# A change to a kernel

A Trainium2 kernel in Tile. Each change is traced through the code before it is run; then its result is given, and at the end why.

## The inputs

From the reference program:

~~~python
kernel_name = 'mk_conv_attn_hybrid_d4_conv_nchw96_3f3673'
~~~

The reference program's inputs, by name, type and shape:

~~~text
x: float32 [4, 96, 64, 64]
L0_conv_Win: float32 [192, 96]
L0_conv_conv_w: float32 [192, 1, 3, 3]
L0_conv_conv_b: float32 [192]
L0_conv_sel_w: float32 [4, 38, 192]
L0_conv_dt_w: float32 [4, 192, 6]
L0_conv_dt_b: float32 [4, 192]
L0_conv_A_logs: float32 [768, 16]
L0_conv_Ds: float32 [768]
L0_conv_ln_g: float32 [192]
L0_conv_ln_b: float32 [192]
L0_conv_Wout: float32 [96, 192]
L1_conv_w1: float32 [576, 96]
L1_conv_g1: float32 [576]
L1_conv_b1: float32 [576]
L1_conv_m1: float32 [576]
L1_conv_v1: float32 [576]
L1_conv_wd: float32 [576, 1, 3, 3]
L1_conv_gd: float32 [576]
L1_conv_bd: float32 [576]
L1_conv_md: float32 [576]
L1_conv_vd: float32 [576]
L1_conv_w2: float32 [96, 576]
L1_conv_g2: float32 [96]
L1_conv_b2: float32 [96]
L1_conv_m2: float32 [96]
L1_conv_v2: float32 [96]
L2_attn_w1: float32 [192, 96]
L2_attn_bn1_gamma: float32 [192]
L2_attn_bn1_beta: float32 [192]
L2_attn_bn1_mean: float32 [192]
L2_attn_bn1_var: float32 [192]
L2_attn_r: float32 [192, 192]
L2_attn_i: float32 [192, 192]
L2_attn_rb: float32 [192]
L2_attn_ib: float32 [192]
L2_attn_w2: float32 [96, 192]
L2_attn_bn2_gamma: float32 [96]
L2_attn_bn2_beta: float32 [96]
L2_attn_bn2_mean: float32 [96]
L2_attn_bn2_var: float32 [96]
L2_ffn_W1: float32 [384, 96]
L2_ffn_b1: float32 [384]
L2_ffn_W2: float32 [96, 384]
L2_ffn_b2: float32 [96]
L3_attn_Wqkv: float32 [96, 288]
L3_attn_bqkv: float32 [288]
L3_attn_Wff: float32 [96, 96]
L3_attn_bff: float32 [96]
L3_ffn_W1: float32 [384, 96]
L3_ffn_b1: float32 [384]
L3_ffn_W2: float32 [96, 384]
L3_ffn_b2: float32 [96]
~~~

## The kernel

This version passes the check below. Parts that the changes do not touch are left out, as marked.

~~~python
# ... lines 1 to 4 stand in the diff
from concourse import mybir
from concourse._compat import with_exitstack
F32 = mybir.dt.float32
F16 = mybir.dt.float16
F8 = mybir.dt.float8e5
AF = mybir.ActivationFunctionType
ALU = mybir.AluOpType
AX = mybir.AxisListType
PSUM = bass.MemoryType.PSUM
B, C, H, W = 4, 96, 64, 64
L = H * W
K, NS, R, DI = 4, 16, 6, 192
# ... lines 17 to 19 left out
CH = 512
NCH = L // CH
RPC = CH // W
NTOK = L // 128
NI, NJ = DI // 32, NS // 4
ROWB = 256
KORDER = (0, 1, 3, 2)
SCAN = {"rep_d": 3, "rep_g": 3, "rep_BC": 5, "db": 3, "hc": 5}
POOL_C = (1, 3, 6, 8, 10)
# ... lines 29 to 36 stand in the diff
COLS = [
    ("convb_a", 1), ("convb_b", 1), ("ds_a", 4), ("ds_b", 4), ("one", 1),
    ("lng_a", 1), ("lng_b", 1), ("lnb_a", 1), ("lnb_b", 1),
    ("gd", 5), ("bd", 5), ("md", 5), ("vd", 5),
    ("g2", 1), ("b2", 1), ("m2", 1), ("v2", 1),
    ("bn2_g", 1), ("bn2_b", 1), ("bn2_m", 1), ("bn2_v", 1),
    ("f2_b1", 3), ("f2_b2", 1), ("f3_b1", 3), ("f3_b2", 1), ("bff", 1),
]
PREP = [("alog", 96), ("wd", 6 * NG)]
ROWS = [
    ("convw", 9 * DI), ("g1", HID), ("b1", HID), ("m1", HID), ("v1", HID), ("g2", C), ("v2", C),
    ("bn1_g", DI), ("bn1_b", DI), ("bn1_m", DI), ("bn1_v", DI), ("bn2_g", C), ("bn2_v", C),
    ("rd", DI), ("id", DI),
]
CST = [
    ("ident", 128), ("two", 128), ("cen_a", ROWB), ("cen_b", ROWB), ("stack", 32), ("diag", 32), ("grp", C), ("mean_a", C), ("mean_b", C),
    ("cen", 128), ("mean", 128), ("r1", 128), ("r2", 128), ("mask", C),
]
def _offsets(fields):
    at, out = 0, {}
    for name, n in fields:
        out[name] = slice(at, at + n)
# ... lines 59 to 65 left out
def hybrid_kernel(ctx: ExitStack, tc: tile.TileContext, a: dict):
    pe, ac, dv = ((lambda us, banks=0, ind=False, e=e: (e, us, banks, ind)) for e in ("pe", "act", "dve"))
    wait = lambda n: ("wait", n, 0, False)
    nc = tc.nc
    mm = nc.tensor.matmul
    act = nc.scalar.activation
    load = nc.sync.dma_start
# ... lines 73 to 79 left out
    alone = []
# ... lines 81 to 83 left out
    def bank(tag="mm", turn=True):
        if alone and tag == "mm" and turn:
            tag = turns(alone)
        if tag == "mm":
            held_banks[0] += 1
        return psum.tile([128, CH], F32, name=f"ps_{tag}", tag=tag, bufs=BANKS[tag])
    held_banks, freed = [0], [0]
    def free(n=1):
        held_banks[0] -= n
# ... lines 93 to 97 left out
    def const(name, rows=slice(0, 128)):
        return cst[rows, CS[name]]
    def col(name, i=0, rows=slice(0, 128)):
        at = COL[name].start + i
# ... lines 102 to 123 left out
    def big(name):
        return bp.tile([128, 6144], F32, name=name, tag="big", bufs=2)
# ... lines 126 to 128 left out
    def tmp(name, shape=(128, CH), dtype=F32):
        if alone and dtype == F32:
            tag = turns(spare)
            if tag in SCAN:
                return pair(tag)[:, 0, : shape[1]]
        return bp.tile(list(shape), dtype, name=name, tag="tmp", bufs=TMP)
    def arrival(name):
        return bp.tile([128, CH], F32, name=name, tag="in", bufs=IN)
    def images(name, shape, zero=None, sets=2):
# ... lines 138 to 147 left out
    d_y = [images(f"y{k}_", [NCH, 256, CH]) for k in range(K)]
    d_yt = images("yt_", [NCH, DI, CH])
    d_skip = images("skip_", [NCH, DI, CH], sets=B)
    d_x1 = images("x1_", [128, H + 2, W + 2], lambda t: store(t, a["padded"]))
# ... lines 152 to 154 left out
    def split(t):
        return t.rearrange("p (a b) -> p a b", a=RPC)
# ... lines 157 to 167 left out
    skips = small.tile([128, 2, 128], F32, name="skips")
    w1 = small.tile([128, HID], F32, name="w1")
# ... lines 170 to 186 left out
    def scratch(t):
        at = 0
        def take(parts, *shape):
# ... lines 190 to 195 left out
    def first_weights():
        take = scratch(big("weights"))
# ... lines 198 to 204 left out
        nc.vector.tensor_copy(ident16, const("ident", slice(0, C))[:, :C])
# ... lines 206 to 213 left out
        nc.vector.tensor_scalar(skips[:, 0], const("ident"), ds_a, None, ALU.mult)
        nc.vector.tensor_scalar(skips[:, 1], const("two"), ds_b, None, ALU.mult)
    def later_weights():
        for t, n in ((w1, "w1_t"), (w2, "w2_t"), (wkv, "wkv"), (wq, "wq_t"), (wff, "wff"), (wa2, "wa2_t")):
            load(t, a[n])
        take = scratch(big("weights"))
# ... lines 220 to 225 left out
        yield wait(4)
# ... lines 227 to 235 left out
        for wc, lo in ((wc_a, 0), (wc_b, 128)):
# ... lines 237 to 261 left out
        take = scratch(big("weights"))
# ... lines 263 to 271 left out
        for at in (0, 1):
            load(rib[64 * at : 64 * at + 1], a["rib"][at : at + 1])
        yield wait(4)
        n = 2 * NG
        dg = take(128, n, 32)
        for part in range(3):
# ... lines 278 to 283 left out
            yield wait(1)
            store(diags[:, n * part : n * part + n, :], dg)
            yield wait(2)
# ... lines 287 to 302 left out
        for at in (0, 1):
            nc.vector.tensor_scalar(rib[64 * at : 64 * at + 1], rib[64 * at : 64 * at + 1], 64.0, None, ALU.mult)
        take = scratch(big("weights"))
        floats = []
        for n in ("f2", "f3"):
            w1f, w2f = take(128, FF), take(128, 3, C)
            load(w1f, a[f"{n}_w1_t"])
            load(w2f, a[f"{n}_w2_t"])
            floats.append((w1f, w2f))
        yield wait(3)
        for n, (w1f, w2f), (wq1, wq2, bq) in zip(("f2", "f3"), floats, ffn):
            yield dv(1.5)
# ... lines 315 to 322 left out
    def later(out, t):
        to_store.append((out, t))
    def flush():
        while to_store:
            store(*to_store.pop(0))
    def ahead(n, first, items):
        items, got = list(items), []
        for i, item in enumerate(items):
# ... lines 331 to 336 stand in the diff
        load(t, a["x"][b][:, chunk(c)])
        return t
    def arriving(b):
        return ahead(2, lambda c: fetch_image(b, c, arrival), range(NCH))
    def group_norm(b, chunks):
        st = tmp("st")[:C, : NCH * nc.vector.BN_STATS_DIM].rearrange("p (c s) -> p c s", c=NCH)
        for c, t in chunks:
            if c == 0:
                yield wait(2)
            yield dv(0.7)
            nc.vector.bn_stats(st[:, c, :], t)
        mv = bp.tile([C, 2], F32, name="gn_mv", bufs=1)
        yield dv(0.2)
        nc.vector.bn_aggr(mv, st.rearrange("p c s -> p (c s)"))
        grp = const("grp", slice(0, C))
        gm = norms_of[b] = small.tile([C, 4], F32, name=f"gn{b}")
        yield pe(0.3, 1)
        p = bank()
        mm(p[:C, 0:1], lhsT=grp, rhs=mv[:, 0:1], start=True, stop=True)
        yield dv(0.4)
        nc.vector.tensor_copy(gm[:, 0:1], p[:C, 0:1])
        free()
        nc.vector.tensor_sub(gm[:, 1:2], mv[:, 0:1], gm[:, 0:1])
        nc.vector.scalar_tensor_tensor(gm[:, 1:2], gm[:, 1:2], gm[:, 1:2], mv[:, 1:2], ALU.mult, ALU.add)
        yield pe(0.3, 1)
        p = bank()
# ... lines 363 to 368 left out
    def normalised(b, chunks, there):
        for c, t in chunks:
            if c == 0 and b > 0:
                yield wait(2)
# ... lines 373 to 376 left out
    def input_conv(b, u, c, there, done):
        while not there.issuperset(range(min(c + 3, NCH))):
            yield wait(1)
# ... lines 380 to 383 left out
        for e in (0, 1):
            for t in range(9):
                yield pe(0.9, int(t == 0), True)
                if t == 0:
                    p = bank()
                mm(p, lhsT=taps[:, t, 0:128], rhs=window(t, c + e), start=t == 0, stop=t == 8)
            yield ac(0.6)
            act(ua[:, chunk(c + e)], p, AF.Identity, bias=col("convb_a"))
            free()
        for t in range(9):
            yield pe(0.9, int(t == 0), True)
            if t == 0:
                p = bank()
            for e in (0, 1):
                mm(p[64 * e : 64 * e + 64], lhsT=taps[:, t, 128:DI], rhs=window(t, c + e), start=t == 0, stop=t == 8)
        for e in (0, 1):
            for dup in (0, 64):
                yield ac(0.6)
                act(ub[dup : dup + 64, chunk(c + e)], p[64 * e : 64 * e + 64], AF.Identity,
                    bias=col("convb_b", rows=slice(64 * e, 64 * e + 64)))
        free()
        yield ac(4.8)
        with tc.high_priority():
            cs = slice(c * CH, (c + 2) * CH)
            act(ua[:, cs], ua[:, cs], AF.Silu)
            last = act(ub[:, cs], ub[:, cs], AF.Silu)
            with tc.issue_after(last.ins) if clock[0] < 0 else nullcontext():
                nc.scalar.preload_act_table_set("natural_log_exp_and_others")
        for e in (c, c + 1):
            later(d_skip[b][e][:128], ua[:, chunk(e)])
            later(d_skip[b][e][128:], ub[:64, chunk(e)])
# ... lines 415 to 422 stand in the diff
        mm(p, lhsT=sel[:, o, 0, :], rhs=view(ua, o, c), start=True, stop=False)
        mm(p, lhsT=sel[:, o, 1, :], rhs=view(ub, o, c), start=False, stop=True)
        yield ac(0.7)
        xd = tmp("xd")
        act(xd, p, AF.Identity, bias=col("one"))
        free()
        for e in (0, 1):
            later(d_bc[o + 2 * e][i][c], xd[64 * e : 64 * e + 2 * NS])
        for part in range(3):
            yield pe(0.9, 1, part > 0)
            p = bank()
            if part < 2:
                mm(p, lhsT=dtw[:, o + 2 * part, 0:128], rhs=xd, start=True, stop=True)
                at = [(slice(0, 128), o + 2 * part, slice(0, 128))]
            else:
                for e in (0, 1):
                    mm(p[64 * e : 64 * e + 64], lhsT=dtw[:, o + 2 * e, 128:DI], rhs=xd, start=True, stop=True)
                at = [(slice(64 * e, 64 * e + 64), o + 2 * e, slice(128, DI)) for e in (0, 1)]
            yield ac(0.65)
            z = tmp("z")
            act(z, p, AF.Abs)
            yield ac(0.65)
            act(z, z, AF.Exp, scale=-1.0)
            yield ac(0.65)
            act(z, z, AF.Ln, bias=1.0)
            yield dv(0.7)
            nc.vector.scalar_tensor_tensor(p, p, 0.0, z, ALU.max, ALU.add)
            yield dv(0.85)
            g = tmp("g")
# ... lines 452 to 458 stand in the diff
                later(d_delta[k][i][c][ch], z[rows])
        traced[b].add((o, c))
    def turn(b):
        im = b % 2
        while scanned[b] < 3 * NCH:
            yield wait(1)
        parts = [big("ya"), big("yb")]
        for lo in (0, 128):
# ... lines 467 to 529 stand in the diff
    def output_norm(b, c, x, y):
        im = b % 2
        q = []
        for lo in (0, 128):
            yield pe(1.8, 1, lo > 0)
            p = bank()
            mm(p, lhsT=const("cen_a")[:, lo : lo + 128], rhs=y[0], start=True, stop=False)
            mm(p, lhsT=const("cen_b")[:, lo : lo + 128], rhs=y[1], start=False, stop=True)
            yield ac(0.7)
            s = tmp("sq")
            act(s, p, AF.Square)
            free()
            q.append(s)
        yield pe(1.8, 1)
        v = bank()
        mm(v[:C], lhsT=const("mean_a"), rhs=q[0], start=True, stop=False)
        mm(v[:C], lhsT=const("mean_b"), rhs=q[1], start=False, stop=True)
        yield ac(1.3)
        r = q[0]
        rsqrt(r[:C], v[:C])
        free()
        yield pe(1.8, 1, True)
        po = bank()
        mm(po[:C], lhsT=wc_a, rhs=y[0], start=True, stop=False)
        mm(po[:C], lhsT=wc_b, rhs=y[1], start=False, stop=True)
        yield dv(0.7)
        nc.vector.tensor_mul(po[:C], r[:C], po[:C])
        yield dv(0.75)
        nc.vector.scalar_tensor_tensor(x[:C], po[:C], wout_bias, x[:C], ALU.add, ALU.add)
        free()
# ... lines 560 to 568 stand in the diff
            ring = held["h"][:, : 8 * 8 * (W + 2)].rearrange("p (s r w) -> p s r w", s=8, r=8)
            held["wd"] = held["w"][:, : 6 * NG * 32].rearrange("p (g o x m) -> p g o x m", g=NG, o=2, x=3)
            held["ring"] = ring
            at = [(held["h"], 8 * 8 * (W + 2) + n * CH) for n in range(3)]
            at += [(held["w"], 6 * NG * 32 + 18 * (W + 2) + n * CH) for n in range(2)]
            held["spare"] = [t[:, lo : lo + CH] for t, lo in at]
# ... lines 575 to 620 stand in the diff
                po = bank()
                for q in range(NQ):
                    if q == NQ - 1:
                        yield pe(1.8)
                    mm(po[:C], lhsT=w2[:, q, :], rhs=h2[2 * q + out], start=q == 0, stop=False)
                mm(po[:C], lhsT=w2[:, NQ + out, :], rhs=h2[2 * NQ], start=False, stop=True)
                for half in (0, 1):
                    yield dv(0.6)
                    nc.vector.scalar_tensor_tensor(
                        o[half].rearrange("p (r o w) -> p r o w", o=2, w=W)[:C, :, out, :],
                        split(po[:C])[:, 4 * half : 4 * half + 4, :], t2,
# ... lines 632 to 645 stand in the diff
            for _ in range(NCH):
                while not to_norm:
# ... lines 648 to 654 stand in the diff
        mm(p, lhsT=const("cen", slice(0, x.shape[0])), rhs=x, start=True, stop=True)
        yield ac(0.7)
        r = tmp("r")
        act(r, p, AF.Square)
        yield pe(0.9, 1)
        v = bank()
        mm(v, lhsT=const("mean"), rhs=r, start=True, stop=True)
        yield ac(1.3)
        rsqrt(r, v)
        free()
        yield dv(0.85)
        if out.dtype == F8:
            nc.vector.tensor_tensor(out, r, p, ALU.mult, saturate=False)
        else:
            nc.vector.tensor_mul(out, split(r[:rows]), split(p[:rows]))
        free()
    def feed_forward(x, weights):
        wq1, wq2, bq = weights
        xq = tmp("xq", (128, CH), F8)
        yield from layer_norm(x[:C], xq)
        hq = tmp("hq", (128, 3, CH), F8)
        for m in range(3):
            yield pe(0.5, 1, m > 0)
            p = bank()
            mm(p, lhsT=wq1[:, m * 128 : (m + 1) * 128], rhs=xq, start=True, stop=True)
            yield ac(0.65)
# ... lines 681 to 684 left out
            act(acc, acc, AF.Relu, bias=bq[:, m : m + 1])
            yield ac(0.65)
            nc.scalar.activation(hq[:, m, :], acc, AF.Copy, saturate=False)
        yield pe(1.4, 1)
        p = bank()
        for m in range(3):
            mm(p[:C], lhsT=wq2[:, m, :], rhs=hq[:, m, :], start=m == 0, stop=m == 2)
        yield ac(0.65)
        acc = tmp("acc16", (128, CH), F16)
        nc.scalar.copy(acc[:C], p[:C])
        free()
        yield ac(0.65)
        act(acc[:C], acc[:C], AF.Identity, bias=bq[:C, 3:4])
        yield pe(1.4, 1)
        p = bank()
        mm(p[:C], lhsT=ident16, rhs=acc[:C], start=True, stop=False)
        mm(p[:C], lhsT=const("ident", slice(0, C))[:, :C], rhs=x[:C], start=False, stop=True)
        yield ac(0.65)
        nc.scalar.copy(x[:C], p[:C])
        free()
    def load_x(src, c):
        x = arrival("xc")
        load(x[:C], src[:C, chunk(c)])
        return x
    def spectral(b, hh):
        im = b % 2
# ... lines 711 to 787 stand in the diff
    halves_of = {}
    def layers_2_and_3(b):
        im = b % 2
        small_sums = {}
        def layer_2(c):
            x, first = load_x(d_x2[im], c), load_x(d_half[im], c)
            yield wait(3)
            yield pe(2.7, 1)
            p = bank()
            mm(p[:C], lhsT=wa2[:C, 0, :], rhs=first[:C], start=True, stop=False)
            mm(p[:C], lhsT=wa2[:, 1, :], rhs=halves_of[b][:, chunk(c)], start=False, stop=False)
            mm(p[:C], lhsT=const("ident", slice(0, C))[:, :C], rhs=x[:C], start=False, stop=True)
            yield ac(0.65)
            act(x[:C], p[:C], AF.Identity, bias=ta2)
            free()
            yield from feed_forward(x, ffn[0])
            later(d_x4[im][:C, chunk(c)], x[:C])
            yield from layer_norm(x[:C], xn_rows(c, C), C)
            kv = [tmp("kv"), tmp("kv")]
            for half, t in enumerate(kv):
                yield pe(0.9, 1, half > 0)
                p = bank()
# ... lines 810 to 818 left out
            for n in range(4):
                of = kv[n // 2][:, 2 * C * (n % 2) : 2 * C * (n % 2) + 2 * C]
# ... lines 821 to 828 left out
        def product():
            vk = small_sums["vk"]
            yield dv(0.2)
            nc.vector.tensor_mul(vk, vk, const("mask", slice(0, C)))
            yield pe(0.3, 1)
            p = bank()
            mm(p[:C, :C], lhsT=vk, rhs=wff, start=True, stop=True)
            yield dv(0.2)
            m1 = tmp("m1")[:C, :C]
            nc.vector.tensor_copy(m1, p[:C, :C])
            free()
            yield pe(0.3, 1)
            p = bank()
            mm(p[: C + 1, :C], lhsT=wq, rhs=m1, start=True, stop=True)
            yield dv(0.2)
            nc.vector.tensor_copy(m2[: C + 1], p[: C + 1, :C])
            free()
        def layer_3(c):
            x = load_x(d_x4[im], c)
            yield wait(3)
            yield pe(1.8, 1)
            p = bank()
            mm(p[:C], lhsT=m2, rhs=xn_rows(c), start=True, stop=False)
            mm(p[:C], lhsT=const("ident", slice(0, C))[:, :C], rhs=x[:C], start=False, stop=True)
            yield ac(0.65)
            act(x[:C], p[:C], AF.Identity, bias=col("bff", rows=slice(0, C)))
            free()
            yield from feed_forward(x, ffn[1])
            later(a["out"][b][:, chunk(c)], x[:C])
        return [
            Stage("spectral", 1, spectral(b, 0)),
# ... lines 860 to 866 stand in the diff
        def memory():
            u.extend([big("ua")[:, :L], big("ub")[:, :L]])
            if b > 0:
                yield from normalised(b, arriving(b), there)
                return
            chunks = [(c, fetch_image(b, c, tmp)) for c in range(NCH)]
            load(cst[:, CS["grp"]], a["cst"][:, CS["grp"]])
            load(cols, a["cols"])
            first_weights()
            yield from group_norm(b, chunks)
            yield from normalised(b, chunks, there)
        streams = [memory()]
        for c in range(0, NCH, 2):
            streams.append(input_conv(b, u, c, there, done))
# ... lines 881 to 892 stand in the diff
        out += middle(0) + layers_2_and_3(0) + front(3)
        for b in (1, 2):
            out += middle(b) + layers_2_and_3(b)
        return out
    def scans(stages):
        steps = []
        for b in range(B):
            for k in KORDER:
                for n in range(NCH):
                    steps.append({"b": b, "k": k, "c": NCH - 1 - n if k >= 2 else n, "n": n, "BC": {}, "d": {}, "g": {}})
        units = []
        for number, step in enumerate(steps):
            step["at"] = number % (K * NCH)
            u = 0
            for which, chans in enumerate(PASSES):
                for j in range(NJ):
                    for i in chans:
                        units.append({"step": step, "number": number, "u": u, "j": j, "i": i, "pass": which,
                                      "pool": u in POOL_C})
                        u += 1
        def load_states(step, j):
            t = pair("rep_BC")
            of = d_bc[step["k"]][step["b"] % 3][step["c"], 8 * j : 8 * j + 8].rearrange("(s e) l -> s (e l)", e=2)
            load(t.rearrange("p e l -> p (e l)"), of.unsqueeze(0).to_broadcast([32, 4, 2 * CH]))
            step["BC"][j] = t
        def load_channels(step, i, name):
            t = pair(f"rep_{name}")
            of = (d_delta if name == "d" else d_du)[step["k"]][step["b"] % 3][step["c"], 64 * i : 64 * i + 64]
# ... lines 921 to 929 left out
        def fetch(step, what):
            for name, i in what:
                if name == "BC":
                    load_states(step, i)
                else:
                    load_channels(step, i, name)
        both = lambda t: t.unsqueeze(1).to_broadcast([128, 2, CH])
        def inputs(x):
            x["db"] = pair("db")
            nc.gpsimd.tensor_mul(x["db"], x["step"]["g"][x["i"]], both(x["step"]["BC"][x["j"]][:, 0]))
        def decays(x, last):
            x["da"] = []
            for e in (0, 1):
                if last is not None:
                    keep(last, e)
                av = (x["step"]["k"] * NI + 2 * x["i"] + e) * NJ + x["j"]
                x["da"].append(bank("da"))
                act(x["da"][e], x["step"]["d"][x["i"]][:, e], AF.Exp, scale=aneg[:, av : av + 1])
        def states(x):
            step, u = x["step"], x["u"]
            order = slice(None, None, -1) if step["k"] >= 2 else slice(None)
            x["hc"] = pair("hc")
            x["h"] = [x["hc"][:, e] for e in (0, 1)] if x["pool"] else x["da"]
            for e in (0, 1):
                start = 0.0 if step["n"] == 0 else steps[x["number"] - 1]["last"][:, 2 * u + e : 2 * u + e + 1]
                nc.vector.tensor_tensor_scan(
                    x["h"][e][:, order], x["da"][e][:, order], x["db"][:, e, order], start, ALU.mult, ALU.add
                )
                if not x["pool"]:
                    x["made"] = nc.vector.tensor_mul(x["hc"][:, e], x["h"][e], x["step"]["BC"][x["j"]][:, 1])
        def keep(x, e):
            step, u = x["step"], x["u"]
            if step["n"] < NCH - 1:
                if "last" not in step:
                    step["last"] = sp.tile([128, NI * NJ], F32, name="state")
                end = 0 if step["k"] >= 2 else CH - 1
# ... lines 966 to 979 stand in the diff
            if first:
                step["y"] = bank("y")
            y = step["y"]
            made = None
            for m in (1, 0):
                x = group[m]
                for e in (1, 0):
                    q = 2 * m + e
                    done = mm(y[32 * q : 32 * q + 32], lhsT=const("stack"), rhs=x["hc"][:, e],
                              start=first or (x["pass"] == 0 and x["j"] == 0), stop=last or (x["pass"] == 0 and x["j"] == NJ - 1))
                    if made is None:
                        made = group[0]["made"]
                        tc.add_manual_dep(done.ins, made.ins.name, mybir.DependencyInfo(
                            mybir.DependencyClass.Sync, mybir.DependencyReason.DATA), reason="sums")
            if last:
                yt = sp.tile([128, CH], F32, name="yt")
                nc.scalar.copy(yt, y)
                to = d_y[step["k"]][step["b"] % 2][step["c"]]
                for m in (0, 1):
                    at = 128 * group[0]["pass"] + 64 * m
                    later(to[at : at + 64].rearrange("(p e) l -> e p l", e=2), yt[64 * m : 64 * m + 64])
                if group[0]["pass"] == 1:
# ... lines 1002 to 1007 left out
        for what in LOADS.values():
            fetch(steps[0], what)
        inputs(units[0])
        inputs(units[1])
        decays(units[0], None)
        for slot in range(len(units) + 6):
            clock[0] = slot
            x = units[slot] if slot < len(units) else None
            flush()
            if x is not None:
                if x["u"] == 0:
                    last = len(units) - NCH * PC
                    if slot < last:
                        rate = max(RATE, sum(s.work for s in stages if s not in behind) / (last - slot))
                    else:
                        rate = sum(s.work for s in stages) / (len(units) - slot)
                    if x["number"] > 0:
                        fetch(x["step"], LOADS[PC])
                if x["number"] + 1 < len(steps) and x["u"] in LOADS:
# ... lines 1027 to 1039 stand in the diff
                sums(group)
            for e, (us, most) in SHARE.items():
                room[e] = min(room[e] + us, most)
            tensor[0] = 0.0
            held_banks[0] -= freed[0]
            freed[0] = 0
            owed = min(owed + rate, 8.0)
            while owed > 0.0:
                did = advance(stages)
                if did is None:
# ... lines 1050 to 1052 left out
    clock, tensor = [-1], [0.0]
    room = {e: most for e, (_, most) in SHARE.items()}
    class Stage:
        def __init__(self, name, width, *streams):
            self.name, self.width, self.waiting = name, width, list(streams)
            self.work = WORK[name]
            self.active = []
        def fill(self):
            if to_store:
                return True
            while self.waiting and len(self.active) < self.width:
                stream = {"steps": self.waiting.pop(0), "was": "wait", "at": clock[0]}
                stream["next"] = next(stream["steps"], None)
                if stream["next"] is not None:
                    self.active.append(stream)
            return bool(self.active)
        def step(self, stream):
            engine, us, _, _ = stream["next"]
            stream["was"], stream["next"] = engine, next(stream["steps"], None)
            stream["at"] = clock[0]
            if stream["next"] is None:
                self.active.remove(stream)
            if engine == "wait":
                return 0.0
            self.work = max(self.work - us, 0.0)
            return us
    def fits(stream):
# ... lines 1080 to 1087 stand in the diff
        while stages and not stages[0].fill():
            stages.pop(0)
        if stages:
            banks_left = BANKS["mm"] - held_banks[0]
            for stream in stages[0].active:
                engine, us, banks, _ = stream["next"]
                if banks and banks > banks_left:
                    banks_left = 0
                elif fits(stream):
                    if engine != "wait":
                        room[engine] -= us
                    if engine == "pe":
                        tensor[0] += us
                    return stages[0].step(stream)
        return None
    def force(stages):
        while not stages[0].fill():
            stages.pop(0)
        active = stages[0].active
        flush()
        for n, stream in enumerate(active):
            if not stream["next"][2] or clock[0] < 0 or alone or held_banks[0] + stream["next"][2] <= BANKS["mm"]:
                active.append(active.pop(n))
                stages[0].step(stream)
# ... lines 1112 to 1126 left out
def _constants():
# ... lines 1128 to 1138 left out
    r1 = np.block([[c, -s], [s, c]])
    r2 = np.block([[c, s], [-s, c]])
# ... lines 1141 to 1143 left out
    cst = pack(CS, NCS, {
        "ident": np.eye(128), "two": np.tile(np.eye(64, 128), (2, 1)), "cen_a": wide[:128], "cen_b": wide[128:],
# ... lines 1146 to 1153 left out
    etab = np.concatenate([np.concatenate([c, -s], 2), np.concatenate([s, c], 2)], 0)
    gtab = np.concatenate([c, -s], 0)
# ... lines 1156 to 1165 left out
    def rows128(x, first=0):
# ... lines 1167 to 1210 left out
        at = 64 * (k // 2)
# ... lines 1212 to 1249 left out
~~~

## The check

Each version is built for the chip and then run in the instruction-level simulator with its race detector on. The run must end, and the outputs must be finite and agree with the reference within bounds. A version can fail by a data race, a semaphore race, a deadlock, NaN or inf, wrong values, a read of memory that it has not written, or a refusal by the build. The simulator fills memory that was never written with NaN and refuses most reads of bytes that still belong to an earlier tile. Tile gives a tile its slot at its first write; tiles of one tag take their slots in the order in which the code first writes them, while other ready work may be reordered; a deadlock over slots is found when the kernel is built.

## Change 1, to the kernel above

~~~diff
--- before.py
+++ after.py
@@ -1,4 +1,5 @@
 from contextlib import ExitStack, nullcontext
+from itertools import chain
 import numpy as np
 import concourse.bass as bass
 import concourse.tile as tile
@@ -29,8 +30,8 @@
 TMP, IN = 10, 5
 PC = NI * NJ // 2
 PAIRS = K * NCH * PC
-WORK = {"weights": 47.0, "turn": 40.0, "front": 417.0, "conv": 468.0,
-        "spectral": 111.2, "layer_2": 231.0, "product": 1.2, "layer_3": 153.6}
+WORK = {"weights": 47.0, "turn": 70.0, "front": 417.0, "conv": 447.0,
+        "spectral": 111.2, "layer_2": 231.0, "product": 1.2, "layer_3": 153.6, "layer_3_turn": 223.6}
 RATE = 6.0
 SHARE = {"pe": (3.0, 3.2), "act": (2.4, 3.0), "dve": (1.2, 1.7)}
 NQ, NG, NPAIR = 4, HID // 32, H // 2
@@ -331,6 +332,22 @@
             while len(got) < min(i + 1 + n, len(items)):
                 got.append(first(items[len(got)]))
             yield item, got[i]
+    def in_turn(items, make, matmuls, take, evict, depth=2):
+        made = []
+        def oldest():
+            p, item, at = made.pop(0)
+            yield take[:3] + (at,)
+            evict(p, item)
+            free()
+        for n, item in enumerate(items):
+            yield make[:3] + (n > 0,)
+            p = bank()
+            matmuls(p, item)
+            made.append((p, item, clock[0]))
+            if len(made) == depth:
+                yield from oldest()
+        while made:
+            yield from oldest()
     norms_of = [None] * B
     def fetch_image(b, c, new):
         t = new("x")[:C]
@@ -415,8 +432,10 @@
             done.add(e)
     def scan_inputs(b, u, o, c, done):
         i = b % 3
-        while not done.issuperset([c] if o == 0 else range(NCH)):
-            yield wait(1)
+        if not done.issuperset([c] if o == 0 else range(NCH)):
+            while not done.issuperset([c] if o == 0 else range(NCH)):
+                yield wait(1)
+            yield wait(2)
         ua, ub = u
         yield pe(1.8, 1)
         p = bank()
@@ -452,7 +471,7 @@
             nc.vector.tensor_mul(split(g), split(p), view(ub if part == 2 else ua, o, c))
             for rows, k, ch in at:
                 later(d_du[k][i][c][ch], g[rows])
-            yield ac(0.6, 0, True)
+            yield ac(0.6)
             nc.scalar.copy(z, p)
             free()
             for rows, k, ch in at:
@@ -467,63 +486,63 @@
             for t, k in zip(parts, (1, 3)):
                 load(t[:, :L].rearrange("p (c l) -> p c l", c=NCH),
                      d_y[k][im][:, lo : lo + 128, :].rearrange("c p l -> p c l"))
-            yield wait(10)
-            m, weights = (128, const("ident")) if lo == 0 else (64, const("two")[:, :64])
-            for c in reversed(range(NCH)):
-                yield pe(1.9, 1, True)
-                p = bank()[:m]
+            def fetch(c):
+                y, u = (t[:, L + c % 4 * CH : L + c % 4 * CH + CH] for t in parts)
+                load(y, d_y[0][im][c, lo : lo + 128])
+                load(u[: min(128, DI - lo)], d_skip[b][c, lo : min(lo + 128, DI)])
+                return y, u
+            whole = lo == 0
+            m, add = (128, const("ident")) if whole else (64, const("two")[:, :64])
+            skip = skips[:, 0] if whole else skips[:64, 1, :64]
+            def added(p, of):
+                c, (y, u) = of
+                p = p[:m]
                 for n, t in enumerate(parts):
                     rhs = t[:, :L].rearrange("p (w h) -> p h w", h=H)[:, c * RPC : (c + 1) * RPC, :]
-                    mm(split(p), lhsT=weights, rhs=rhs, start=n == 0, stop=n == 1)
-                yield ac(0.6)
+                    mm(split(p), lhsT=add, rhs=rhs, start=n == 0, stop=False)
+                mm(p, lhsT=add, rhs=y, start=False, stop=False)
+                mm(p, lhsT=skip, rhs=u[: skip.shape[0]], start=False, stop=True)
+            def stored(p, of):
                 s = tmp("yrow")[:m]
-                nc.scalar.copy(s, p)
-                free()
-                later(d_yt[im][c][lo : lo + m], s)
+                nc.scalar.copy(s, p[:m])
+                later(d_yt[im][of[0]][lo : lo + m], s)
+            chunks = ahead(1, fetch, reversed(range(NCH)))
+            first = next(chunks)
+            yield wait(10)
+            yield from in_turn(chain([first], chunks), pe(3.8, 1), added, ac(0.6), stored)
             yield wait(2)
     def scan_outputs(b, done):
-        parts = lambda c: [of[c] for of in (d_skip[b], d_yt[b % 2], d_y[0][b % 2], d_y[2][b % 2])]
         there = lambda c: scanned[b] >= 4 * NCH - c
-        def fetch(*of):
-            s = arrival("ypart")
-            at = 0
-            for x in of:
-                load(s[at : at + x.shape[0]], x)
-                at += x.shape[0]
-            return s
+        def fetch(c):
+            out = []
+            for of in (d_yt[b % 2][c], d_y[2][b % 2][c]):
+                for part in (of[:128], of[128:]):
+                    s = arrival("ypart")
+                    load(s[: part.shape[0]], part)
+                    out.append(s[: part.shape[0]])
+            return out[0], out[2], out[1], out[3]
         coming = None
         for c in reversed(range(NCH)):
             while not there(c):
                 yield wait(1)
             if coming is None:
-                coming = [fetch(of[:128]) for of in parts(c)]
+                coming = fetch(c)
                 yield wait(3)
-            whole, coming = coming, None
-            yield pe(1.8, 1)
-            p = bank()
-            for n in range(4):
-                if n == 2:
-                    yield pe(1.8)
-                mm(p, lhsT=const("ident") if n else skips[:, 0], rhs=whole[n], start=n == 0, stop=n == 3)
-            yield ac(0.6)
-            y = [tmp("yrow")]
-            nc.scalar.copy(y[0], p)
-            free()
-            skip, yt, y0, y2 = parts(c)
-            stacked = [fetch(skip[128:], yt[128:]), fetch(y0[128:]), fetch(y2[128:])]
-            yield wait(2)
-            yield pe(2.7, 1)
-            p = bank()
-            for n, s in enumerate(stacked):
-                mm(p, lhsT=const("two") if n else skips[:, 1], rhs=s, start=n == 0, stop=n == 2)
-            yield ac(0.6)
-            y.append(tmp("yrow"))
-            nc.scalar.copy(y[1], p)
-            free()
+            parts, coming = coming, None
+            y = []
+            for name, of in (("ident", parts[:2]), ("two", parts[2:])):
+                yield pe(1.8, 1, name == "two")
+                p = bank()
+                for n, s in enumerate(of):
+                    mm(p, lhsT=const(name, slice(0, s.shape[0])), rhs=s, start=n == 0, stop=n == 1)
+                yield ac(0.6)
+                y.append(tmp("yrow"))
+                nc.scalar.copy(y[-1], p)
+                free()
             x = tmp("xc")
             load(x[:C], a["x"][b][:, chunk(c)])
             if c > 0 and there(c - 1):
-                coming = [fetch(of[:128]) for of in parts(c - 1)]
+                coming = fetch(c - 1)
             yield from output_norm(b, c, x, y)
             yield wait(1)
             done.add(c)
@@ -560,9 +579,8 @@
         later(d_x1[im][:C, 1 + c * RPC : 1 + (c + 1) * RPC, 1 : W + 1], split(x[:C]))
     def conv_block(b):
         im = b % 2
-        held = {}
+        held = {"read": 0}
         quads = [list(range(q, min(q + 4, NG))) for q in range(0, NG, 4)]
-        slot = 0
         def memory():
             held["w"], held["h"] = big("wd"), big("h1")
             load(held["w"][:, : 6 * NG * 32].rearrange("p (g m) -> p g m", m=32), diags)
@@ -575,46 +593,52 @@
             yield dv(0.3)
             for edge in (0, W + 1):
                 nc.vector.memset(ring[:, :, :, edge : edge + 1], 0.0)
-        def hidden(xin, g, ready):
-            nonlocal slot
-            yield pe(0.9, 1, True)
-            p = bank()
-            for r in range(4):
-                mm(p[32 * r : 32 * r + 32], lhsT=w1[:, 32 * g : 32 * g + 32], rhs=xin[:, r : r + 15 : 2, 1 : W + 1],
-                   start=True, stop=True)
-            yield ac(0.6)
-            h = held["ring"][:, slot % 8]
-            slot += 1
-            act(h[:, :, 1 : W + 1], split(p), AF.Relu)
-            free()
-            ready.append(h)
+        def expansions():
+            yield from memory()
+            for c in reversed(range(NCH // 2)):
+                while max(2 * c - 1, 0) not in done or held.get("xin") is not None:
+                    yield wait(1)
+                at = 6 * NG * 32
+                xin = held["w"][:, at : at + 18 * (W + 2)].rearrange("p (r w) -> p r w", r=18)
+                load(xin, d_x1[im][:, 16 * c : 16 * c + 18, :])
+                held["xin"] = xin
+                yield wait(3)
+                for g in range(NG):
+                    while len(ready) - held["read"] == 8:
+                        yield wait(1)
+                    yield pe(0.9, 1, True)
+                    p = bank()
+                    for n in range(4):
+                        mm(p[32 * n : 32 * n + 32], lhsT=w1[:, 32 * g : 32 * g + 32], rhs=xin[:, n : n + 15 : 2, 1 : W + 1],
+                           start=True, stop=True)
+                    yield ac(0.6)
+                    h = held["ring"][:, len(ready) % 8]
+                    act(h[:, :, 1 : W + 1], split(p), AF.Relu)
+                    free()
+                    ready.append((h, clock[0]))
         def rows(c):
-            at = 6 * NG * 32
-            xin = held["w"][:, at : at + 18 * (W + 2)].rearrange("p (r w) -> p r w", r=18)
-            load(xin, d_x1[im][:, 16 * c : 16 * c + 18, :])
-            yield wait(3)
-            h2, ready = [], []
-            for g in quads[0]:
-                yield from hidden(xin, g, ready)
+            h2 = []
             for q, groups in enumerate(quads):
-                coming = list(quads[q + 1]) if q + 1 < len(quads) else []
-                here, ready = ready, []
-                for out in ((0, 1) if len(groups) == 4 else (0,)):
+                first = held["read"]
+                while len(ready) < first + len(groups) or (ready[first + len(groups) - 1][1] == clock[0] and not alone):
+                    yield wait(1)
+                xin, here = held["xin"], [h for h, _ in ready[first : first + len(groups)]]
+                outs = (0, 1) if len(groups) == 4 else (0,)
+                for out in outs:
                     where = [(i, out) for i in range(4)] if len(groups) == 4 else [(i, o) for o in (0, 1) for i in (0, 1)]
-                    yield pe(2.7, 1, out > 0)
+                    yield pe(2.7, 1, True)
                     p = bank()
                     for dx in range(3):
                         for n, (i, o) in enumerate(where):
                             mm(p[32 * n : 32 * n + 32], lhsT=held["wd"][:, groups[i], o, dx, :],
                                rhs=here[i][:, :, dx : dx + W], start=dx == 0, stop=dx == 2)
+                    if out == outs[-1]:
+                        held["read"] += len(groups)
                     yield ac(0.8)
                     h = held["spare"][len(h2) // 2] if len(h2) % 2 == 0 else tmp("h2")
                     act(h, p, AF.Relu, bias=td[:, q : q + 1], scale=sd[:, q : q + 1])
                     free()
                     h2.append(h)
-                    for _ in range(2):
-                        if coming:
-                            yield from hidden(xin, coming.pop(0), ready)
             o = [tmp("o"), tmp("o")]
             for out in (0, 1):
                 yield pe(2.7, 1, out > 0)
@@ -632,14 +656,14 @@
                         xin[:C, 8 * half + 1 + out : 8 * half + 8 + out : 2, 1 : W + 1], ALU.add, ALU.add,
                     )
                 free()
+            held["xin"] = None
             for half in (0, 1):
                 later(d_x2[im][:C, chunk(2 * c + half)], o[half][:C])
                 to_norm.append((o[half], 2 * c + half))
-        done, to_norm = set(), []
+        done, to_norm, ready = set(), [], []
         def blocks():
-            yield from memory()
             for c in reversed(range(NCH // 2)):
-                while max(2 * c - 1, 0) not in done:
+                while held.get("xin") is None:
                     yield wait(1)
                 yield from rows(c)
         def norms():
@@ -648,7 +672,7 @@
                     yield wait(1)
                 x, c = to_norm.pop(0)
                 yield from layer_norm(x[:C], xn_rows(c, C), C)
-        return [Stage("conv", 3, norms(), scan_outputs(b, done), blocks())]
+        return [Stage("conv", 4, norms(), scan_outputs(b, done), blocks(), expansions())]
     def layer_norm(x, out, rows=128):
         yield pe(0.9, 1)
         p = bank()
@@ -711,77 +735,66 @@
         tok = xn.rearrange("p a b -> p b a")
         hs = slice(hh * C, (hh + 1) * C)
         d = big("d").rearrange("p (h n) -> p h n", h=C)
-        for g in range(16):
-            yield pe(0.7, 1, g > 0)
-            p = bank()
+        def times(p, g):
             for e in range(4):
                 for s in (0, 64):
                     mm(p[s : s + 64, e * C : (e + 1) * C], lhsT=tok[:, g * 4 + e, :], rhs=wa1[:, hs],
                        start=True, stop=True)
-            yield dv(0.8)
+        def diagonal(p, g):
             nc.vector.scalar_tensor_tensor(
                 d[:, :, g * 4 : g * 4 + 4].rearrange("p h n -> p n h"),
                 p[:, : 4 * C].rearrange("p (n h) -> p n h", n=4), 0.0,
                 rdid[:, hs].unsqueeze(1).to_broadcast([128, 4, C]), ALU.max, ALU.mult,
             )
-            free()
             if g == 0:
                 for at in (0, 64):
                     one = d[at : at + 1, :, 0]
                     nc.vector.tensor_add(one, one, rib[at : at + 1, hs])
-        z = big("z").rearrange("p (k h) -> p k h", k=64)
-        for g in range(C // 8):
-            yield pe(0.7, 1, g > 0)
-            p = bank()
-            for e in range(8):
-                for s in (0, 64):
-                    mm(p[s : s + 64, e * 64 : (e + 1) * 64], lhsT=d[:, g * 8 + e, :],
-                       rhs=const("r1")[:, s : s + 64], start=True, stop=True)
-            yield ac(1.1)
-            nc.scalar.copy(z[:, :, g * 8 : g * 8 + 8], p.rearrange("p (h k) -> p k h", h=8))
-            free()
+        yield from in_turn(range(16), pe(0.7, 1), times, dv(0.8), diagonal)
         def table(name, g, n):
             t = arrival("tab").rearrange("p (a b) -> p a b", a=n)
             load(t, a[name][:, g * n : g * n + n, :])
             return t
+        def transform(of, r):
+            def product(p, g):
+                for e in range(8):
+                    for s in (0, 64):
+                        mm(p[s : s + 64, e * 64 : (e + 1) * 64], lhsT=of[:, g * 8 + e, :],
+                           rhs=const(r)[:, s : s + 64], start=True, stop=True)
+            return product
+        tables = ahead(2, lambda g: table("etab", g, 4), range(16))
+        first = next(tables)
+        z = big("z").rearrange("p (k h) -> p k h", k=64)
+        yield from in_turn(
+            range(C // 8), pe(0.7, 1), transform(d, "r1"), ac(1.1),
+            lambda p, g: nc.scalar.copy(z[:, :, g * 8 : g * 8 + 8], p.rearrange("p (h k) -> p k h", h=8)))
         f = big("f").rearrange("p (h k) -> p h k", h=C)
-        for g, tab in ahead(2, lambda g: table("etab", g, 4), range(16)):
-            if g == 0:
-                yield wait(3)
-            yield pe(0.7, 1, True)
-            p = bank()
+        def twiddled(p, of):
+            g, tab = of
             for e in range(4):
                 mm(p[:, e * C : (e + 1) * C], lhsT=tab[:, e, :], rhs=z[:, g * 4 + e, :], start=True, stop=True)
-            yield ac(0.9)
-            act(f[:, :, g * 4 : g * 4 + 4].rearrange("p h k -> p k h"),
-                p[:, : 4 * C].rearrange("p (k h) -> p k h", k=4), AF.Relu)
-            free()
+        yield from in_turn(
+            chain([first], tables), pe(0.7, 1), twiddled, ac(0.9),
+            lambda p, of: act(f[:, :, of[0] * 4 : of[0] * 4 + 4].rearrange("p h k -> p k h"),
+                              p[:, : 4 * C].rearrange("p (k h) -> p k h", k=4), AF.Relu))
+        tables = ahead(2, lambda g: table("gtab", g, 8), range(8))
+        first = next(tables)
         v = big("v").rearrange("p (n h) -> p n h", n=64)
-        for g in range(C // 8):
-            yield pe(0.7, 1, g > 0)
-            p = bank()
-            for e in range(8):
-                for s in (0, 64):
-                    mm(p[s : s + 64, e * 64 : (e + 1) * 64], lhsT=f[:, g * 8 + e, :],
-                       rhs=const("r2")[:, s : s + 64], start=True, stop=True)
-            yield ac(1.1)
-            nc.scalar.copy(v[:, :, g * 8 : g * 8 + 8].rearrange("p n h -> p h n"),
-                           p.rearrange("p (h n) -> p h n", h=8))
-            free()
+        yield from in_turn(
+            range(C // 8), pe(0.7, 1), transform(f, "r2"), ac(1.1),
+            lambda p, g: nc.scalar.copy(v[:, :, g * 8 : g * 8 + 8].rearrange("p n h -> p h n"),
+                                        p.rearrange("p (h n) -> p h n", h=8)))
         yf = big("y")[:, :L]
         y = yf.rearrange("p (a b) -> p a b", a=64)
         load(yf[C:], a["zeros"][: 128 - C])
-        for g, tab in ahead(2, lambda g: table("gtab", g, 8), range(8)):
-            if g == 0:
-                yield wait(3)
-            yield pe(1.2, 1, True)
-            p = bank()
+        def back(p, of):
+            g, tab = of
             for e in range(8):
                 mm(p[:C, e * 64 : (e + 1) * 64], lhsT=v[:, g * 8 + e, :], rhs=tab[:, e, :], start=True, stop=True)
-            yield ac(1.1)
-            nc.scalar.copy(y[:C, :, g * 8 : g * 8 + 8].rearrange("p a b -> p b a"),
-                           p[:C].rearrange("p (b a) -> p b a", b=8))
-            free()
+        yield from in_turn(
+            chain([first], tables), pe(1.2, 1), back, ac(1.1),
+            lambda p, of: nc.scalar.copy(y[:C, :, of[0] * 8 : of[0] * 8 + 8].rearrange("p a b -> p b a"),
+                                         p[:C].rearrange("p (b a) -> p b a", b=8)))
         halves_of[b] = yf
         if hh == 0:
             later(d_half[im], yf[:C])
@@ -860,7 +873,8 @@
             Stage("spectral", 1, spectral(b, 1)),
             Stage("layer_2", 3, *(layer_2(c) for c in range(NCH))),
             Stage("product", 1, product()),
-            Stage("layer_3", 3, *(layer_3(c) for c in range(NCH))),
+            Stage("layer_3", 3, *(layer_3(c) for c in range(NCH))) if b not in (1, 2) else
+            Stage("layer_3_turn", 4, turn(b + 1), *(layer_3(c) for c in range(NCH))),
         ]
     def front(b):
         u, there, done = [], set(), set()
@@ -881,12 +895,12 @@
             for e in (c, c + 1):
                 streams.append(scan_inputs(b, u, 0, e, done))
         streams += [scan_inputs(b, u, 1, c, done) for c in range(NCH)]
-        return [Stage("front", 3, *streams)]
+        return [Stage("front", 3 if b == 0 else 4, *streams)]
     PASSES = ((0, 1), (2,))
     scanned = [0] * B
     traced = [set() for _ in range(B)]
     def middle(b):
-        return [Stage("turn", 1, turn(b))] + conv_block(b)
+        return ([] if b >= 2 else [Stage("turn", 1, turn(b))]) + conv_block(b)
     def plan():
         stats = (group_norm(b, arriving(b)) for b in range(1, B))
         out = [Stage("weights", 2, later_weights(), *stats)] + front(1) + front(2)
@@ -966,14 +980,14 @@
                 to = step["last"][:, 2 * u : 2 * u + 2]
                 if not x["pool"]:
                     nc.scalar.copy(to[:, e : e + 1], x["h"][e][:, end : end + 1])
-                elif e == 1:
-                    nc.scalar.copy(to, x["hc"][:, :, end])
+                elif e == 0:
+                    nc.gpsimd.tensor_copy(to, x["hc"][:, :, end])
         def product(x):
             x["made"] = nc.gpsimd.tensor_mul(x["hc"], x["hc"], both(x["step"]["BC"][x["j"]][:, 1]))
         due = {}
         for at in range(1, len(units), 2):
             group = units[at - 1 : at + 1]
-            when = max(at - 1 + n + (3 if x["pool"] else 2) for n, x in enumerate(group))
+            when = at + 2
             due.setdefault(when, []).append(group)
         def sums(group):
             step, first, last = group[0]["step"], group[0]["j"] == 0, group[1]["j"] == NJ - 1
@@ -1027,13 +1041,13 @@
                     if x["u"] == 4:
                         need(steps[x["number"] + 1])
                     fetch(steps[x["number"] + 1], LOADS[x["u"]])
-            if slot + 2 < len(units):
-                inputs(units[slot + 2])
             if slot + 1 < len(units):
                 decays(units[slot + 1], units[slot - 1] if slot > 0 else None)
             if 0 < slot <= len(units):
                 if units[slot - 1]["pool"]:
                     product(units[slot - 1])
+            if slot + 2 < len(units):
+                inputs(units[slot + 2])
             if x is not None:
                 states(x)
             for group in due.get(slot, ()):
@@ -1080,8 +1094,11 @@
         engine, us, banks, ind = stream["next"]
         if engine == "wait":
             return clock[0] >= stream["at"] + us
-        if not (ind or stream["was"] in ("wait", engine) or stream["at"] < clock[0]):
-            if stream["was"] != "pe" or tensor[0] > 2.6:
+        was, at = stream["was"], stream["at"]
+        if type(ind) is int:
+            ind, was, at = False, "pe", ind
+        if not (ind or was in ("wait", engine) or at < clock[0]):
+            if (was, engine) != ("pe", "act") or tensor[0] > 1.9:
                 return False
         return room[engine] >= us / 2
     def advance(stages):
~~~

### Trace

1. Hunks in order.
- Import of `chain`; `WORK` gains `layer_3_turn`.
- New `in_turn`: up to two `mm` banks held, eviction one item late.
- `scan_inputs`: extra `wait(2)`, one pacing flag dropped.
- `turn`: `fetch` loads `d_y[0]` and `d_skip` into tail columns of `big` tiles `ya`, `yb`; four matmuls per chunk.
- `scan_outputs`: `fetch` takes four `in` tiles; two sums of two matmuls.
- `conv_block`: new stream `expansions` fills `ring` and `xin`; `rows` consumes through `ready`, `held["read"]`; width 4.
- `spectral`: five loops go through `in_turn`; first table loads are traced one loop earlier (tag `in`).
- Plan: `turn(b + 1)` runs beside `layer_3` for b = 1, 2; `front` width 4 for b > 0.
- `keep`: pool branch moves to GpSimd and to `e == 0`; `due` becomes `at + 2`; `inputs` is traced after `product`.
- `fits`: an integer `ind` carries the matmul's slot.

2. `in_turn` bank count. Item 0: bank, `made` = 1. Item 1: bank, `made` = 2, `oldest()` evicts item 0 and frees. Each later item takes one and frees one; the tail loop evicts the last. Peak is two banks. `at` is `clock[0]`, an int, so `type(ind) is int` separates it from the bool `n > 0`. Could a stream holding one bank starve for its second? Every other bank holder in the printed stages reaches `free()` or holds at most two (`layer_norm`: `p` and `v`, with `v` requested while `p` is held). `BANKS["mm"]` and the end of `force` are left out.

3. `turn` tail columns. `L + c % 4 * CH` runs from 4096 (c = 0, 4) to 5632 (c = 3, 7), ending at 6144, the tile width. With `ahead(1, ...)` and c = 7 down to 0, `next(chunks)` loads 7 and 6 (slots 3, 2). Chunk 5 (slot 1) is loaded when item 6 is drawn, chunk 3 (slot 3) when item 4 is drawn, after `added` for 7 is traced. A slot is rewritten three items after its reader, and Tile orders that write after the read. The second pass rewrites the same tiles after all first-pass matmuls are traced.

4. `turn` shapes. For lo = 128, `d_y[0][im][c, 128:256]` is 128 rows; `u[:64]` takes `d_skip` rows 128:192, written by `later(d_skip[b][e][128:], ub[:64, ...])`. `skips[:64, 1, :64]` is `two` rows 0:64 times `ds_b`, a 64×64 diagonal, with `rhs=u[:64]`. Only the first matmul has `start`, all four cover `p[:m]`. Previously `skips[:, 1]` multiplied the stack of skip (rows 0:64) and `yt` (rows 64:128); the first 64 rows carry the skip scale, the same rows used now. `d_y[0]` is complete since `KORDER` puts k = 0 first and `turn` waits for `scanned[b] >= 3 * NCH`.

5. `scan_outputs`. `fetch` returns yt[:128], y2[:128], yt[128:192] (64 rows), y2[128:256] (128 rows). The `two` sum uses `const("two", slice(0, 64))`, eye(64,128), against 64 rows, then all of `two` against 128 rows; both write 128 output partitions, with 64:128 zero. Total per channel is skip·ds + y0 + y1 + y3 + y2, as before. Four `in` tiles against `IN` = 5; `coming` is fetched only after the previous four are read by traced matmuls. No other conv stream calls `arrival`.

6. Ring. Eight slots; `expansions` stalls on `len(ready) - held["read"] == 8`. The test sits before the `pe` yield and only this stream appends, so the gap cannot pass 8 before `act` writes slot `len(ready) % 8`. `held["read"]` rises after the last matmuls on `here` are traced. `HID` is left out; five `gd` columns and the `(0, 1)` pairs in `where` fit NG = 18: quads 4, 4, 4, 4, 2. Entries 0–7 fill, read goes 4, 8, 12, 16, 18. Entry 18 waits on `held["xin"] = None`, set after the residual reads of `xin` are traced, so the reload follows them. The next `blocks` trip waits for `xin` to be set again. `rows` touches `wd` and `spare` only after `memory()`.

7. Does `memory()` take its two `big` slots earlier? Width 4 starts it on the same `fill` as the old third stream did. The ring matmuls are column tiles of one bank, each with its own quadrant.

8. `spectral` tables. Etab 0, 1, 2 are loaded before the `z` loop, three of five `in` slots, and the stage has width 1. Table i + 2 is fetched when item i is drawn, after matmuls of i − 1. Gtab 0–2 follow the last etab matmul. `big` rotation d, z, f, v, y keeps its order: `f` is first written at an eviction after all reads of `d`, `v` after all reads of `z`. The `g == 0` `rib` add follows the write of `d[:, :, 0:4]`.

9. `layer_3_turn`: are `big` slots free? Before it stand `v` and `y` of `spectral(b, 1)`; `y` is last read in `layer_2`, a finished stage. So `ya`, `yb` both get slots. `d_yt[(b + 1) % 2]` was last read in `middle(b - 1)`, long traced. `d_y[k][(b+1) % 2]` is overwritten only by image b + 3, which for b ≥ 1 does not exist. Three `layer_3` streams hold three `in` tiles and at most `xq`, `hq`, `acc` each in `tmp`; `xq` dies after the third matmul and `r` after its product, plus one `yrow`, within 10. In the middle `fill` refuses to start streams while `to_store` is non-empty, so `conv_block` reads `d_yt` after the flush.

10. `keep` for a pool unit. At slot s, `decays(units[s+1], units[s-1])` calls `keep(last, 0)`, which copies `hc[:, :, end]`, both halves, written by `states` at slot s − 1. `product(units[s-1])` overwrites `hc` in place and is traced next, so the copy sees h before the C factor. Both operands are SBUF, legal for GpSimd; both instructions use the same partitions per core. `state` is allocated before the branch.

11. `due`. Old `when` was max(at − 1 + 2 or 3, at + 2 or 3), so only groups with a pool second unit move, from at + 3 to at + 2. `product(units[at])` is traced at slot at + 1, before `sums` at at + 2, so `hc` and `made` exist. `hc` lives shorter, easing its 5 slots. All groups now fall in order of `at`. `inputs` later in the slot still precedes `states` of that unit by two slots; `db` has three live, as `SCAN` gives.

12. `front` width 4 adds a stream holding `xd`, `z`, `g`: four `scan_inputs` streams could hold up to 12 `tmp` tiles against `TMP` = 10. Earlier parts' `z` and `g` die at the flush. All four holding three at once needs four banks, since `z` and `g` live while `p` is held; with three banks the peak is 4 + 6 = 10 plus unflushed stores. A slot shortage stalls a write until a release, and becomes a cycle only if the releasing reader sits behind it; the bank limit that decides this is left out.

13. Weighing. No printed line shows a stale read, a wrong sum or an illegal operand. The riskiest new access is the ring rewrite in `expansions`, closed by `while len(ready) - held["read"] == 8`. The remaining exposure is a slot cycle on `tmp` from the wider `front`, possible but not shown. The forecast is a pass.

Verdict before the run: it passes the check (chance of passing: 62 in 100).

### Result

The version passed the check. It also gave the right result on a Trainium2 chip.

## Why change 1 passed

A near version deadlocked:

~~~text
DeadlockException: Deadlock detected!
Tile xc_30388 (needed by I-30389, InstDMACopy from kernel.py::731) is waiting for a slot of tag 'in' of pool 'beside' (bufs=5); all of that tag's slots are held by xc_30386, ypart_30378, ypart_30379, ypart_30382, ypart_30383.
If the tiles on a line above must be live at the same time, raise bufs= for their tag or give some of them another tag.
  line 1263, in kernel: with tile.TileContext(nc) as tc:
~~~

From that version to this one:

~~~diff
--- before.py
+++ after.py
@@ -488,5 +488,5 @@
                      d_y[k][im][:, lo : lo + 128, :].rearrange("c p l -> p c l"))
             def fetch(c):
-                y, u = arrival("ypart"), arrival("ypart")
+                y, u = (t[:, L + c % 4 * CH : L + c % 4 * CH + CH] for t in parts)
                 load(y, d_y[0][im][c, lo : lo + 128])
                 load(u[: min(128, DI - lo)], d_skip[b][c, lo : min(lo + 128, DI)])
~~~

The place to look at is the new stage `layer_3_turn`, where `turn(b + 1)` runs beside three `layer_3` streams. Each `layer_3` stream takes one slot of tag `in` through `load_x`, and the message gives that tag `bufs=5`. With `ahead(1, fetch, ...)`, `next(chunks)` loads chunks 7 and 6 at once, two buffers each.

The line that keeps it right is `y, u = (t[:, L + c % 4 * CH : L + c % 4 * CH + CH] for t in parts)`. It puts those buffers in columns 4096 to 6144 of `ya` and `yb`, so `turn` takes no `in` slot.

The near version wrote `arrival("ypart"), arrival("ypart")`: 4 + 3 = 7 tiles for 5 slots. The message shows four `ypart` tiles and `xc_30386` holding all five, with `xc_30388` waiting. It does not name the stage or the cycle. Likely the `added` matmuls that release `ypart`, traced after `wait(10)`, stand behind the `layer_3` matmul that reads `xc_30388`, traced after `wait(3)`.

The rule comes from the message and the check's terms: tiles of one tag that are live together must fit `bufs`, and they are first written in code order. The four `ypart` tiles of `scan_outputs` are safe because no other `conv` stream calls `arrival`.

The trace in hindsight. Steps 3 and 9 decided it: the tail columns end at 6144, and `in` carries three tiles beside `turn`. The trace never joined them, and step 13 ranked the ring rewrite as riskiest instead of the `in` count. Step 9's "Three `layer_3` streams" holds while `turn` is active; width 4 admits a fourth if `turn` ends first, 4 of 5 slots. Steps 2 and 12 rested on the left-out `BANKS`, step 6 on an inferred NG = 18, step 9's `tmp` count on left-out lines of `feed_forward`. The build finds slot deadlocks, so the pass settles the `tmp` doubt of step 12; the pass settles the bank doubt of step 2 too.

To carry over. When a change merges a prefetching stream into another stage or widens a stage, add up per pool tag the tiles that all its streams hold at once, lookahead included, and compare the sum with `bufs`. If the sum is over, check whether the readers that release the slots stand, for instance on an engine listed in `manual_schedule`, behind the write that waits or behind work that needs it, such as the reader of its tile.
